# A change to a kernel

A Trainium2 kernel in raw Bass. Each change is traced through the code before it is run; then its result is given, and at the end why.

## The inputs

The reference program's inputs, by name, type and shape:

~~~text
x: float32 [16, 256, 256]
ctx_1024: float32 [16, 256, 256]
L0_attn_w_qkv: float32 [256, 768]
L0_attn_w_o: float32 [256, 256]
L0_xattn_Wq: float32 [256, 256]
L0_xattn_bq: float32 [256]
L0_xattn_Wk: float32 [256, 256]
L0_xattn_bk: float32 [256]
L0_xattn_Wv: float32 [256, 256]
L0_xattn_bv: float32 [256]
L0_xattn_Wo: float32 [256, 256]
L0_xattn_bo: float32 [256]
L0_ffn_w_gate: int32 [768, 256]
L0_ffn_w_up: int32 [768, 256]
L0_ffn_w_down: int32 [256, 768]
~~~

## The kernel

This version passes the check below. Parts that the changes do not touch are left out, as marked.

~~~python
from contextlib import ExitStack
import concourse.bass as bass
from concourse import mybir
P = 128
SEQS, SEQ, D = 16, 256, 256
HEADS, HD = 16, 16
HIDDEN = 768
TT = SEQ // P
DK = D // P
HK = HIDDEN // P
PAIRS = HEADS // 2
SLOT = P // 2
TERMS = 3 * HD
VW = 32
VSTEP = 20
VCOLS = HEADS * VSTEP + VW - VSTEP
EPS = 1e-5
MASKED = -1e30
# ... lines 19 to 21 left out
WEIGHTS = ["sq", "sk", "sv", "so", "cq", "ck", "cv", "co"]
BUFFERS = ("s0", "s1", "c0", "c1")
BLOCKS = {"q": ("hi", "hi", "lo"), "k": ("lo", "hi", "hi")}
BANKS = 3
# ... lines 26 to 31 stand in the diff
WEIGH_AT = {"s": (3, 4, 7, 9), "c": (3, 4, 7, 8)}
PLACES = {
    ("split", "x"): ("s", -12.55), ("project", "sq"): ("s", -10.2), ("project", "sk"): ("s", -5.1), ("value", "sv"): ("s", -2.3),
    ("maxima", "s"): ("s", 7.8), ("normalise", "s", 0): ("s", 20.5), ("normalise", "s", 1): ("s", 20.51), ("turn", "s"): ("s", 21.5),
# ... lines 36 to 42 left out
ELSEWHERE = {
    ("split", "x"): {0: -4.6, 1: -7.55, 2: -8.5, 12: -13.6, 15: -6.6}, ("project", "sq"): {0: -2.3, 1: -5.3, 2: -6.3, 15: -4.5},
    ("project", "sk"): {0: -1.3, 1: -3.3, 2: -4.3, 15: -3.3}, ("value", "sv"): {0: -0.3, 1: -3.3, 15: -2.2},
    ("transpose", "x1"): {0: 24.65, 1: 24.65, 15: 24.65}, ("project", "cq"): {0: 25.7, 1: 25.7, 14: 28.9, 15: 25.7},
    ("transpose", "x2"): {13: 26.65, 14: 26.65, 15: 24.65}, ("gate", "", 0): {13: 28.7, 14: 27.7, 15: 24.7},
    ("up", "", 0): {12: 30.8, 13: 28.75, 14: 27.75, 15: 24.72}, ("gate", "", 1): {12: 30.85, 13: 29.7, 14: 28.7, 15: 24.75},
    ("up", "", 1): {0: 31.55, 13: 29.75, 14: 28.75, 15: 25.75}, ("gate", "", 2): {12: 32.6, 13: 30.7, 14: 29.7, 15: 25.8},
# ... lines 50 to 55 stand in the diff
        at.append((t, len(at), step))
# ... lines 57 to 62 stand in the diff
                put(t0 + pair + 0.1, "scores", kind, n, pair)
                put(t0 + LAG + pair + 0.2, "exps", kind, n, pair)
                if kind == "s":
                    put(t0 + pair + 0.3, "mask", kind, n, pair)
            for w in range(4):
                put(t0 + LAG + WEIGH_AT[kind][w], "weigh", kind, n, w)
    for place, (kind, offset) in PLACES.items():
# ... lines 70 to 80 stand in the diff
STAGE = {(kind, n): stage_of(kind, n) for kind in "sc" for n in range(SEQS)}
BUFFER = {(kind, n): kind + str(n % 2) for kind, n in STAGE}
BUFFER["s", 2], BUFFER["c", SEQS - 2], BUFFER["c", SEQS - 1] = "c1", "s0", "s1"
IN_ORDER = sorted(STAGE, key=STAGE.get)
USED_BEFORE = {}
for at, stage in enumerate(IN_ORDER):
    USED_BEFORE[stage] = next((other for other in reversed(IN_ORDER[:at]) if BUFFER[other] == BUFFER[stage]), None)
def signals(step):
    kind, what, n, i = step
    out = {}
    if kind in BANKED:
        out["made"] = 1
        out[drained_by(step)] = 1
    if kind in ("transpose", "project", "turn", "gate"):
# ... lines 95 to 110 stand in the diff
            out["masked"] = 1
    if kind == "weigh":
        out["summed"] = out["unweighed"] = 1
    if kind == "split":
        out["split"] = 1
        out["loaded_" + what] = 16
    if kind == "norm":
        out["stats"] = out["normed"] = 1
        if what == "y":
            out[f"stored{n % ROWS}"] = 16
        if what == "s":
            out[f"loaded_rows{n % ROWS}"] = 16
    if (kind, what) == ("transpose", "x1"):
        out["residual"] = 1
# ... lines 125 to 153 stand in the diff
    stack = ExitStack()
    with stack:
        def sb(name, shape, dt=f32):
            return stack.enter_context(nc.sbuf_tensor(name, shape, dt))
# ... lines 158 to 161 left out
        ident = sb("ident", [P, P])
# ... lines 163 to 165 left out
        b_vo = sb("b_vo", [P, 2, D])
        half = sb("half", [P, 2])
        stacks = {w + b: sb(f"stack_{w}{b}", [P, PAIRS, SEQ], f32r) for b in BUFFERS for w in "qk"}
        values = {b: sb("values_" + b, [P, TT, VCOLS]) for b in BUFFERS}
        landed = {w: sb("landed_" + w, [P, DK, SEQ]) for w in ("x", "ctx")}
        t_hi = {w: sb("t_hi_" + w, [P, DK, SEQ], f32r) for w in ("x", "ctx", "x1", "x2")}
        t_lo = {w: sb("t_lo_" + w, [P, DK, SEQ], f32r) for w in ("x", "ctx", "x1", "x2")}
        rows = [sb(f"rows{b}", [P, TT, D]) for b in range(ROWS)]
        p_hi = [sb(f"p_hi{b}", [P, 2, SEQ], f32r) for b in range(2)]
        p_lo = [sb(f"p_lo{b}", [P, 2, SEQ], f32r) for b in range(2)]
        probs = sb("probs", [P, PROBS, 2, 2 * SEQ])
        o_un = sb("o_un", [P, 4, SEQ])
        o_tok = sb("o_tok", [P, TT, D])
# ... lines 179 to 185 stand in the diff
        h_lo = sb("h_lo", [P, HK, SEQ], f32r)
        tanh = sb("tanh", [P, 2, SEQ])
        hidden = [sb(f"hidden{b}", [P, 2, SEQ]) for b in range(2)]
        bn = sb("bn", [P, 2, 6])
# ... lines 190 to 205 stand in the diff
        def flat(t):
            return t[:].rearrange("p a b c -> p (a b c)") if len(t.shape) == 4 else t[:].rearrange("p a b -> p (a b)")
        w_hi2, w_lo2 = flat(w_hi), flat(w_lo)
        WCOLS = DK * D
        flat_probs = flat(probs)
# ... lines 211 to 223 stand in the diff
        def token_rows(dram, n):
            return dram.rearrange("(n t p) d -> n p t d", t=TT, p=P)[n]
        def bank_of(step):
# ... lines 227 to 270 stand in the diff
                        row = s * SLOT + TERMS
                        sp.dma_start(stacks["q" + BUFFER[what, n]][row:row + 1, :, :].bitcast(f32),
                                     max_t[s * PAIRS:(s + 1) * PAIRS, :].bitcast(f32)).then_inc(sem[f"max_sent{STAGE[what, n] % 2}"], 16)
                if (kind, what) == ("weigh", "s") and i == 0:
# ... lines 275 to 281 stand in the diff
                    sp.dma_start(token_rows(out, n), rows[n % ROWS][:]).then_inc(sem[f"stored{n % ROWS}"], 16)
            for b in range(ROWS):
                sp.wait_ge(sem[f"stored{b}"], TOTAL[f"stored{b}"])
        @block.tensor
        def _(pe):
            def split_matmuls(dst, lhs, rhs):
                terms = [(l, r, k) for k in range(DK) for l, r in ((lhs[0], rhs[0]), (lhs[1], rhs[0]), (lhs[0], rhs[1]))]
# ... lines 289 to 296 stand in the diff
                    if held:
                        pe.wait_ge(sem[drained_by(held)], AFTER[held, drained_by(held)])
                if kind == "transpose":
                    pe.wait_ge(sem["normed"], AFTER[("norm", {"x1": "s", "x2": "c"}[what], n, 0), "normed"])
                    for k in range(DK):
                        for tt in range(TT):
                            last = nc.tensor.transpose(two(bank)[:, k, tt * P:(tt + 1) * P],
                                                       rows[n % ROWS][:, tt, k * P:(k + 1) * P], ident[:])
                    last.then_inc(sem["made"], 1)
                if kind in ("project", "value"):
                    src = {"s": "x", "c": "ctx"}[what[0]] if what != "cq" else "x1"
                    if src == "x1":
                        pe.wait_ge(sem["drained"], AFTER[("transpose", "x1", n, 0), "drained"])
# ... lines 310 to 316 stand in the diff
                        if kind == "project":
                            last = split_matmuls(two(bank)[:, m, :],
                                                 [lambda k, w_=w_: w_[:, w, k, cols] for w_ in (w_hi, w_lo)],
                                                 [lambda k, t_=t_: t_[src][:, k, :] for t_ in (t_hi, t_lo)])
                        else:
                            last = split_matmuls(two(bank)[:, m, :],
                                                 [lambda k, t_=t_: t_[src][:, k, cols] for t_ in (t_hi, t_lo)],
                                                 [lambda k, w_=w_: w_[:, w, k, :] for w_ in (w_hi, w_lo)])
                    last.then_inc(sem["made"], 1)
                if kind in ("scores", "exps"):
                    q, k = (stacks[w + BUFFER[what, n]] for w in "qk")
                if kind == "scores":
                    if i == 0:
# ... lines 330 to 354 stand in the diff
                if kind == "exps":
# ... lines 356 to 368 stand in the diff
                    v = values[BUFFER[what, n]]
                    if i == 0:
                        made = ("value", what + "v", n, 0)
                        pe.wait_ge(sem[drained_by(made)], AFTER[made, drained_by(made)])
                    ready = "masked" if what == "s" else "exps"
                    pe.wait_ge(sem[ready], AFTER[("exps", what, n, 2 * i + 1), ready])
                    if AHEAD[step, "unweighed"]:
                        pe.wait_ge(sem["unweighed"], AHEAD[step, "unweighed"])
                    for kt in range(TT):
                        first = P if (kt == 1 and what == "s") else 0
                        for c in range(4):
                            head = 4 * i + c
                            weighed = probs[:, PAIR_AT["exps", what, n, 2 * i + c // 2], c % 2, kt * SEQ:(kt + 1) * SEQ - first]
                            last = nc.tensor.matmul(summed[c * VW:(c + 1) * VW, i % 2, first:SEQ],
                                                    v[:, kt, head * VSTEP:head * VSTEP + VW], weighed,
# ... lines 384 to 397 stand in the diff
                    for g in range(4):
                        last = nc.tensor.transpose(bank[:, g * P:(g + 1) * P], o_un[:, g, i * P:(i + 1) * P], ident[:])
                    last.then_inc(sem["made"], 1)
                if kind == "turn":
                    pe.wait_ge(sem["drained"], AFTER[("normalise", what, n, 1), "drained"])
                    for k in range(DK):
                        for tt in range(TT):
                            last = nc.tensor.transpose(two(bank)[:, k, tt * P:(tt + 1) * P], o_tok[:, tt, k * P:(k + 1) * P], ident[:])
                    last.then_inc(sem["made"], 1)
# ... lines 407 to 413 stand in the diff
                        last = split_matmuls(two(bank)[:, m, :],
                                             [lambda k, t_=t_: t_[:, k, tok] for t_ in (o_hi, o_lo)],
                                             [lambda k, w_=w_: w_[:, w, k, :] for w_ in (w_hi, w_lo)])
                    last.then_inc(sem["made"], 1)
# ... lines 418 to 424 stand in the diff
                            for part in (t_hi["x2"], t_lo["x2"]):
                                last = nc.tensor.matmul(two(bank)[:, c, :], gate_up[:, int(kind == "up"), k, h * P:(h + 1) * P], part[:, k, :],
                                                        start=(k == 0 and part is t_hi["x2"]), stop=(k == DK - 1 and part is t_lo["x2"]))
                    last.then_inc(sem["made"], 1)
                if kind == "down":
                    pe.wait_ge(sem["hidden"], AFTER[("up", "", n, KK - 1), "hidden"])
                    for m in range(TT):
                        tok = slice(m * P, (m + 1) * P)
                        for k in range(HK):
                            for part in (h_hi, h_lo):
                                last = nc.tensor.matmul(two(bank)[:, m, :], part[:, k, tok], down_w[:, k, :],
                                                        start=(k == 0 and part is h_hi), stop=(k == HK - 1 and part is h_lo))
# ... lines 437 to 448 stand in the diff
                    act.wait_ge(sem["made"], AFTER[step, "made"])
                    dst = o_hi if kind == "turn" else t_hi[what]
                    nc.scalar.activation(flat(dst), bank, ACT.Identity).then_inc(sem["high"], 1)
                if kind == "project":
                    place = PLACE[step]
                    act.wait_ge(sem["made"], AFTER[step, "made"])
# ... lines 455 to 458 left out
                    dst = p_hi[place % 2]
                    if what[0] == "s":
                        nc.scalar.activation(flat(dst), bank, ACT.Identity).then_inc(sem["high"], 1)
                    else:
                        first = 0 if what == "cq" else 2
# ... lines 464 to 486 stand in the diff
                    if GATE_AT[step]:
                        before = GATES[GATE_AT[step] - 1]
                        act.wait_ge(sem["drained"], AFTER[before, "drained"])
                    nc.scalar.activation(flat(tanh), bank, ACT.Tanh, scale=0.5 * QSCALE).then_inc(sem["high"], 1)
        @block.vector
        def _(dve):
            own = [0]
            def settle(ins):
# ... lines 495 to 511 stand in the diff
                    bank = bank_of(step)
                if kind in ("transpose", "turn"):
                    dve.wait_ge(sem["high"], AFTER[step, "high"])
                    hi, lo = (o_hi, o_lo) if kind == "turn" else (t_hi[what], t_lo[what])
                    nc.vector.tensor_tensor(flat(lo), bank, flat(hi).bitcast(f32), ALU.subtract).then_inc(sem["drained"], 1)
                if kind == "project":
                    dve.wait_ge(sem["high"], AFTER[step, "high"])
                    hi, lo = p_hi[PLACE[step] % 2], p_lo[PLACE[step] % 2]
                    if what[0] == "s":
                        nc.vector.tensor_tensor(flat(lo), bank, flat(hi).bitcast(f32), ALU.subtract).then_inc(sem["drained"], 1)
                    else:
                        first = 0 if what == "cq" else 2
                        for m in range(2):
                            last = nc.vector.scalar_tensor_tensor(out=lo[:, m, :], in0=two(bank)[:, m, :], scalar=b_qk[:, first + m:first + m + 1],
                                                                  in1=hi[:, m, :].bitcast(f32), op0=ALU.add, op1=ALU.subtract)
                        last.then_inc(sem["drained"], 1)
# ... lines 528 to 534 stand in the diff
                                            b_vo[:, 0, :].rearrange("p (h d) -> p h d", h=HEADS).unsqueeze(1).broadcast_to([P, TT, HEADS, HD]),
                                            ALU.add).then_inc(sem["drained"], 1)
                if (kind, what) == ("scores", "c") or kind == "mask":
# ... lines 538 to 556 stand in the diff
                    settle(nc.vector.reciprocal(inv[:, i, :], heads[:, :, HD]))
                    nc.vector.tensor_tensor(o_tok[:, i, :].rearrange("p (h d) -> p h d", d=HD), heads[:, :, 0:HD],
                                            inv[:, i, :].unsqueeze(2).broadcast_to([P, HEADS, HD]), ALU.mult).then_inc(sem["drained"], 1)
                if kind == "output":
                    mine = rows[n % ROWS]
                    dve.wait_ge(sem["made"], AFTER[step, "made"])
# ... lines 563 to 565 left out
                    else:
                        dve.wait_ge(sem["residual"], AFTER[("transpose", "x1", n, 0), "residual"])
                    nc.vector.tensor_tensor(flat(mine), bank, flat(mine), ALU.add).then_inc(sem["drained"], 1)
                if kind == "gate":
                    at = GATE_AT[step]
                    dve.wait_ge(sem["high"], AFTER[step, "high"])
                    if at >= 2:
                        freed = ("up",) + GATES[at - 2][1:]
                        dve.wait_ge(sem["hidden"], AFTER[freed, "hidden"])
                    nc.vector.scalar_tensor_tensor(out=flat(hidden[at % 2]), in0=flat(tanh), scalar=1.0, in1=bank,
                                                   op0=ALU.add, op1=ALU.mult).then_inc(sem["drained"], 1)
                if kind == "up":
                    gate = ("gate",) + step[1:]
                    mine = flat(hidden[GATE_AT[gate] % 2])
                    dve.wait_ge(sem["made"], AFTER[step, "made"])
                    dve.wait_ge(sem["drained"], AFTER[gate, "drained"])
                    nc.vector.tensor_tensor(mine, bank, mine, ALU.mult).then_inc(sem["drained"], 1)
                if kind == "down":
                    mine = flat(rows[n % ROWS])
                    dve.wait_ge(sem["made"], AFTER[step, "made"])
                    nc.vector.scalar_tensor_tensor(out=mine, in0=bank, scalar=0.5 * QSCALE ** 3, in1=mine,
                                                   op0=ALU.mult, op1=ALU.add).then_inc(sem["drained"], 1)
                if kind == "norm":
                    added = ("down", "", n, 0) if what == "y" else ("output", what, n, 0)
                    dve.wait_ge(sem["drained"], AFTER[added, "drained"])
                    nc.vector.bn_stats(bn[:, 0, :], rows[n % ROWS][:, 0, :])
                    settle(nc.vector.bn_stats(bn[:, 1, :], rows[n % ROWS][:, 1, :]))
                    nc.vector.bn_aggr(moments[what][:, 0, :], bn[:, 0, :])
# ... lines 594 to 625 stand in the diff
                    if n:
                        for reader in READERS[what]:
                            done = reader + (n - 1, 0)
                            pool.wait_ge(sem["made"], AFTER[done, "made"])
# ... lines 630 to 638 stand in the diff
                    nc.gpsimd.affine_select(out=blocks, in_=blocks, compare_op=ALU.is_ge, fill=0.0, base=0,
                                            pattern=[[0, 2], [0, 2], [1, P]], channel_multiplier=-1).then_inc(sem["masked"], 1)
                if kind == "up":
                    gate = ("gate",) + step[1:]
                    mine = flat(hidden[GATE_AT[gate] % 2])
                    hi, lo = (t[:, 2 * i:2 * i + 2, :].rearrange("p a b -> p (a b)") for t in (h_hi, h_lo))
                    pool.wait_ge(sem["drained"], AFTER[step, "drained"])
                    if n:
                        down = ("down", "", n - 1, 0)
                        pool.wait_ge(sem["made"], AFTER[down, "made"])
                    settle(nc.gpsimd.tensor_copy(hi, mine))
                    nc.gpsimd.tensor_tensor(lo, mine, hi.bitcast(f32), ALU.subtract).then_inc(sem["hidden"], 1)
                if kind == "norm":
                    mine, mo = rows[n % ROWS], moments[what]
                    pool.wait_ge(sem["stats"], AFTER[step, "stats"])
# ... lines 654 to 659 left out
                    last.then_inc(sem["normed"], 1)
# ... lines 661 to 664 left out
                    pool.wait_ge(sem["made"], AFTER[step, "made"])
                    nc.gpsimd.tensor_tensor(mine[:], mine[:], b_vo[:, 1, :].unsqueeze(1).broadcast_to([P, TT, D]),
                                            ALU.add).then_inc(sem["residual"], 1)
def _constants():
    import numpy as np
    row = np.arange(P)
    mask = np.where(row[None, :] > row[:, None], MASKED, 0.0).astype(np.float32)
    return np.eye(P, dtype=np.float32), mask
# ... lines 673 to 687 left out
    weights = np.stack([rows(m) for m in mats], 1).reshape(P, -1)
    gate_up = np.stack([rows(a["L0_ffn_w_gate"].T), rows(a["L0_ffn_w_up"].T)], 1).reshape(P, -1)
    down = rows(a["L0_ffn_w_down"].T).reshape(P, -1)
    eye, mask = _constants()
    bias_qk = np.concatenate([by_dimension(a["L0_xattn_b" + n]).reshape(2, P).T for n in "qk"], 1)
    bias_vo = np.broadcast_to(np.stack([a["L0_xattn_bv"], a["L0_xattn_bo"]])[None], (P, 2, D))
# ... lines 694 to 706 left out
~~~

## The check

Each version is built for the chip and then run in the instruction-level simulator with its race detector on. The run must end, and the outputs must be finite and agree with the reference within bounds. A version can fail by a data race, a semaphore race, a deadlock, NaN or inf, wrong values, a read of memory that it has not written, or a refusal by the build. The simulator fills memory that was never written with NaN and refuses most reads of bytes that still belong to an earlier tile.

## Change 1, to the kernel above

~~~diff
--- before.py
+++ after.py
@@ -26,6 +26,8 @@
 PROBS = 3
 ROWS = 5
 KK = HK // 2
+LOTS = 8
+CASTS_AT = 6.4
 LAG = 11
 SELF_AT = {0: 0, 1: 8, 2: 16, **{n: 22 + 16 * (n - 2) for n in range(3, SEQS - 1)}, SEQS - 1: 222}
 CROSS_AT = {**{n: 30 + 16 * n for n in range(SEQS - 4)}, 12: 230, 13: 238, 14: 246, 15: 254}
@@ -50,6 +52,7 @@
     ("up", "", 2): {3: 33.9, 13: 31.75, 14: 29.75, 15: 25.85}, ("down", ""): {1: 35.9, 13: 32.9, 14: 30.9, 15: 26.9},
     ("norm", "y"): {13: 32.95, 14: 30.95, 15: 26.95}, ("split", "ctx"): {12: -10.55, 14: -10.4, 15: -10.6}, ("normalise", "s", 0): {14: 20.4},
 }
+LATER = {"act": {}, "dve": {"transpose": 0.62, "project": 0.62, "turn": 0.62, "gate": 0.62, "up": 0.62}, "pool": {}, "sp": {}}
 def schedule():
     at = []
     def put(t, *step):
@@ -57,6 +60,8 @@
     starts = {"s": SELF_AT, "c": CROSS_AT}
     for order, name in enumerate(WEIGHTS):
         put(-9 + order / 10 if order < 3 else -0.2 + order / 100, "prepare", name, 0, 0)
+    for lot in range(LOTS):
+        put(CASTS_AT + lot / 10, "cast", "", lot, 0)
     for kind in "sc":
         for n, t0 in starts[kind].items():
             for pair in range(PAIRS):
@@ -70,11 +75,17 @@
         for n, t0 in starts[kind].items():
             part = place[2] if len(place) == 3 else 0
             put(t0 + ELSEWHERE.get(place, {}).get(n, offset), place[0], place[1], n, part)
-    return [step for _, _, step in sorted(at)]
-STEPS = schedule()
+    orders = {"pe": [step for _, _, step in sorted(at)]}
+    for engine, later in LATER.items():
+        orders[engine] = [step for _, _, step in sorted((t + later.get(step[0], 0), m, step) for t, m, step in at)]
+    return orders
+ORDERS = schedule()
+STEPS = ORDERS["pe"]
 BANKED = ("maxima", "normalise", "turn", "output", "project", "value", "transpose", "gate", "up", "down")
 def drained_by(step):
     return "drained_act" if step[:2] == ("value", "sv") else "drained"
+def prepared_by(weight):
+    return "prepared" if weight in FIRST_WEIGHTS else "prepared_later"
 def stage_of(kind, n):
     begins = sorted([(t, "s", m) for m, t in SELF_AT.items()] + [(t, "c", m) for m, t in CROSS_AT.items()])
     return [b[1:] for b in begins].index((kind, n))
@@ -95,16 +106,10 @@
         out["high"] = 1
     if kind == "project":
         out["stacked_" + what[1] + BUFFER[what[0], n]] = 96
-    if kind == "scores":
-        out["row_max"] = 1
-        if what == "c":
-            out["scores"] = 1
-    if kind == "mask":
-        out["scores"] = 1
+    if kind == "mask" or (kind, what) == ("scores", "c"):
+        out["scores"] = out["row_max"] = 1
     if kind == "maxima":
         out[f"max_sent{STAGE[what, n] % 2}"] = 32
-        if what == "s":
-            out["gathered"] = 1
     if kind == "exps":
         out["logits"] = out["exps"] = 1
         if what == "s":
@@ -125,29 +130,53 @@
     if kind == "up":
         out["hidden"] = 1
     if kind == "prepare":
-        out["prepared"] = 1
+        out["weight_high"] = 1
+        out["prepared" if what in FIRST_WEIGHTS else "prepared_later"] = 1
+    if kind == "cast":
+        out["ffn_made"] = 1
     return out
+FIRST_WEIGHTS = WEIGHTS[:3]
 NAMES = sorted({name for step in STEPS for name in signals(step)})
+RAISED_BY = {"made": "pe", "scores": "pe", "logits": "pe", "summed": "pe", "high": "act", "exps": "act", "unweighed": "act", "drained_act": "act",
+             "weight_high": "act", "drained": "dve", "row_max": "dve", "stats": "dve", "prepared": "dve", "prepared_later": "pool",
+             "masked": "pool", "split": "pool", "normed": "pool", "residual": "pool", "hidden": "pool", "ffn_made": "pool"}
 def marks():
-    after, ahead, total = {}, {}, {name: 0 for name in NAMES}
-    for step in STEPS:
-        for name in NAMES:
+    after, ahead, total = {}, {}, {}
+    for name in NAMES:
+        total[name] = 0
+        for step in ORDERS[RAISED_BY.get(name, "sp")]:
             ahead[step, name] = total[name]
-        for name, by in signals(step).items():
-            total[name] += by
-            after[step, name] = total[name]
+            by = signals(step).get(name, 0)
+            if by:
+                total[name] += by
+                after[step, name] = total[name]
     return after, ahead, total
 AFTER, AHEAD, TOTAL = marks()
 BANK_OF = {step: i % BANKS for i, step in enumerate(s for s in STEPS if s[0] in BANKED)}
 HELD = [s for s in STEPS if s[0] in BANKED]
 HOLDER = {step: HELD[i - BANKS] if i >= BANKS else None for i, step in enumerate(HELD)}
-ONES = {"ks0": 2, "ks1": 4, "kc1": 6, "kc0": 8, "values": 12}
+ONES = 2 * 16 * len(BUFFERS)
 PROJECTS = [s for s in STEPS if s[0] == "project"]
 PLACE = {step: i for i, step in enumerate(PROJECTS)}
 GATES = [s for s in STEPS if s[0] == "gate"]
 GATE_AT = {step: i for i, step in enumerate(GATES)}
 READERS = {"x": (("project", "sq"), ("project", "sk"), ("value", "sv")), "ctx": (("project", "ck"), ("value", "cv"))}
-PAIR_AT = {step: i % PROBS for i, step in enumerate(s for s in STEPS if s[0] == "exps")}
+EXPS = [s for s in STEPS if s[0] == "exps"]
+PAIR_AT = {step: i % PROBS for i, step in enumerate(EXPS)}
+SCORES = [s for s in STEPS if s[0] == "scores"]
+EARLY = sum(STEPS.index(s) < STEPS.index(EXPS[0]) for s in SCORES) - 1
+LATE = sum(STEPS.index(s) < STEPS.index(SCORES[-1]) for s in EXPS)
+SIDE = {step: i % 2 if i < EARLY else 0 for i, step in enumerate(SCORES)}
+SIDE.update({step: (i - LATE) % 2 if i >= LATE else 1 for i, step in enumerate(EXPS)})
+SIDE_USED = {}
+for at, step in enumerate(SCORES):
+    SIDE_USED[step] = next((other for other in reversed(SCORES[:at]) if SIDE[other] == SIDE[step]), None)
+for at, step in enumerate(EXPS):
+    SIDE_USED[step] = next((other for other in reversed(EXPS[:at]) if SIDE[other] == SIDE[step]), None)
+    if SIDE_USED[step] is None:
+        SIDE_USED[step] = next((other for other in reversed(SCORES) if SIDE[other] == SIDE[step]), None)
+def reduced(scores):
+    return ("mask",) + scores[1:] if scores[1] == "s" else scores
 def decoder_layer(nc, x, xt, ctxt, weights, w_gate_up, w_down, bias_qk, bias_vo, ident_in, mask_in, out):
     f32, f32r, bf16, i32 = mybir.dt.float32, mybir.dt.float32r, mybir.dt.bfloat16, mybir.dt.int32
     ALU, ACT, AX = mybir.AluOpType, mybir.ActivationFunctionType, mybir.AxisListType.X
@@ -179,7 +208,6 @@
         o_hi = sb("o_hi", [P, DK, SEQ], f32r)
         o_lo = sb("o_lo", [P, DK, SEQ], f32r)
         row_max = sb("row_max", [P, 2, 3, HEADS])
-        late_max = sb("late_max", [P, 2, HEADS])
         max_t = sb("max_t", [HEADS, SEQ], f32r)
         inv = sb("inv", [P, 2, HEADS])
         h_hi = sb("h_hi", [P, HK, SEQ], f32r)
@@ -190,16 +218,15 @@
         moments = {w: sb("moments_" + w, [P, TT, 2]) for w in ("s", "c", "y")}
         minus, ve, rstd, shift = (sb(name, [P, TT]) for name in ("minus", "ve", "rstd", "shift"))
         general = stack.enter_context(nc.psum_tensor("general", [P, BANKS, 512], f32))
-        score = stack.enter_context(nc.psum_tensor("score", [P, 2, 512], f32))
-        logit = stack.enter_context(nc.psum_tensor("logit", [P, 2, 512], f32))
+        sides = [stack.enter_context(nc.psum_tensor(name, [P, 2, 512], f32)) for name in ("score", "logit")]
         summed = stack.enter_context(nc.psum_tensor("summed", [P, 2, SEQ], f32))
         sem = {name: stack.enter_context(nc.semaphore(name)) for name in NAMES}
-        lots = WEIGHTS + ["small", "bias_vo", "mask"] + [f"ffn{n}" for n in range(8)]
+        lots = WEIGHTS + ["small", "bias_vo", "mask"] + [f"ffn{n}" for n in range(LOTS)]
         arrived = {name: stack.enter_context(nc.semaphore("arrived_" + name)) for name in lots}
-        weight_high = stack.enter_context(nc.semaphore("weight_high"))
         consts_made = stack.enter_context(nc.semaphore("consts_made"))
+        ones_set = stack.enter_context(nc.semaphore("ones_set"))
         ones_made = stack.enter_context(nc.semaphore("ones_made"))
-        ffn_made = stack.enter_context(nc.semaphore("ffn_made"))
+        values_made = stack.enter_context(nc.semaphore("values_made"))
         dve_own = stack.enter_context(nc.semaphore("dve_own"))
         pool_own = stack.enter_context(nc.semaphore("pool_own"))
         block = stack.enter_context(nc.Block())
@@ -211,13 +238,13 @@
         weight_lot = {w: flat_probs[:, i * WCOLS:(i + 1) * WCOLS] for i, w in enumerate(WEIGHTS[:6])}
         weight_lot["cv"], weight_lot["co"] = flat(hidden[0]), flat(hidden[1])
         gu, dn = flat(gate_up), flat(down_w)
-        FFN_LOTS = [(flat(rows[1]), w_gate_up[:, 0:512], gu[:, 0:512]),
+        FFN_LOTS = [(flat(rows[0]), w_down[:, 512:1024], dn[:, 512:1024]),
+                    (flat(o_un), w_gate_up[:, 2048:3072], gu[:, 2048:3072]),
+                    (flat(o_tok), w_down[:, 0:512], dn[:, 0:512]),
+                    (flat(rows[1]), w_gate_up[:, 0:512], gu[:, 0:512]),
                     (flat(rows[2]), w_gate_up[:, 512:1024], gu[:, 512:1024]),
                     (flat(rows[3]), w_gate_up[:, 1024:1536], gu[:, 1024:1536]),
                     (flat(rows[4]), w_gate_up[:, 1536:2048], gu[:, 1536:2048]),
-                    (flat(o_un), w_gate_up[:, 2048:3072], gu[:, 2048:3072]),
-                    (flat(o_tok), w_down[:, 0:512], dn[:, 0:512]),
-                    (flat(rows[0]), w_down[:, 512:1024], dn[:, 512:1024]),
                     (flat(tanh), w_down[:, 1024:1536], dn[:, 1024:1536])]
         def feature_rows(dram, n):
             return dram.rearrange("(n p) c -> n p c", p=P)[n]
@@ -227,44 +254,52 @@
             return general[:, BANK_OF[step], :]
         def two(bank):
             return bank.rearrange("p (a b) -> p a b", a=2)
+        def landing(eng, what, n):
+            eng.dma_start(flat(landed[what]), feature_rows({"x": xt, "ctx": ctxt}[what], n)).then_inc(sem["loaded_" + what], 16)
         @block.sync
         def _(sp):
-            def landing(what, n):
-                sp.dma_start(flat(landed[what]), feature_rows({"x": xt, "ctx": ctxt}[what], n)).then_inc(sem["loaded_" + what], 16)
-            sp.dma_start(weight_lot["sq"], weights[:, 0:WCOLS]).then_inc(arrived["sq"], 16)
-            landing("x", 0)
-            for i, w in enumerate(WEIGHTS[1:3]):
-                sp.dma_start(weight_lot[w], weights[:, (i + 1) * WCOLS:(i + 2) * WCOLS]).then_inc(arrived[w], 16)
+            def weight(w):
+                at = WEIGHTS.index(w) * WCOLS
+                sp.dma_start(weight_lot[w], weights[:, at:at + WCOLS]).then_inc(arrived[w], 16)
+            weight("sq")
+            weight("sk")
             sp.dma_start(ident[:], ident_in).then_inc(arrived["small"], 16)
             sp.dma_start(b_qk[:], bias_qk).then_inc(arrived["small"], 16)
             sp.dma_start(tanh[:, 0, 0:P], mask_in).then_inc(arrived["mask"], 16)
-            for i, w in enumerate(WEIGHTS[3:]):
-                sp.dma_start(weight_lot[w], weights[:, (i + 3) * WCOLS:(i + 4) * WCOLS]).then_inc(arrived[w], 16)
-            sp.dma_start(b_vo[:], bias_vo).then_inc(arrived["bias_vo"], 16)
-            landing("ctx", 0)
-            for n, (lot, src, _) in enumerate(FFN_LOTS):
-                if n == len(FFN_LOTS) - 1:
-                    sp.wait_ge(consts_made, 1)
-                sp.dma_start(lot.bitcast(i32), src).then_inc(arrived[f"ffn{n}"], 16)
-            for step in STEPS:
+            for w in WEIGHTS[3:]:
+                weight(w)
+            for step in ORDERS["sp"]:
                 kind, what, n, i = step
                 if kind == "split" and n + 1 < SEQS:
                     sp.wait_ge(sem["split"], AFTER[step, "split"])
-                    landing(what, n + 1)
+                    landing(sp, what, n + 1)
                 if kind == "project":
-                    sp.wait_ge(sem["drained"], AFTER[step, "drained"])
                     place, b = PLACE[step] % 2, what[1] + BUFFER[what[0], n]
                     user = USED_BEFORE[what[0], n]
                     if user:
                         sp.wait_ge(sem["logits"], AFTER[("exps",) + user + (PAIRS - 1,), "logits"])
-                    elif what[1] == "k":
-                        sp.wait_ge(ones_made, ONES[b])
-                    for s in range(2):
-                        for blk, part in enumerate(BLOCKS[what[1]]):
-                            row = s * SLOT + blk * HD
-                            src = {"hi": p_hi, "lo": p_lo}[part][place]
-                            sp.dma_start(stacks[b][row:row + HD, :, :].bitcast(f32),
-                                         src[:, s, :].bitcast(f32)).then_inc(sem["stacked_" + b], 16)
+                    for part, tile, ready in (("hi", p_hi, "high"), ("lo", p_lo, "drained")):
+                        sp.wait_ge(sem[ready], AFTER[step, ready])
+                        for s in range(2):
+                            for blk in range(3):
+                                if BLOCKS[what[1]][blk] != part or (n, s, part) == (0, 1, "hi"):
+                                    continue
+                                row = s * SLOT + blk * HD
+                                sp.dma_start(stacks[b][row:row + HD, :, :].bitcast(f32),
+                                             tile[place][:, s, :].bitcast(f32)).then_inc(sem["stacked_" + b], 16)
+                if step == ("project", "sk", 0, 0):
+                    sp.wait_ge(ones_set, 1)
+                    for b in BUFFERS:
+                        for s in range(2):
+                            row = s * SLOT + TERMS
+                            sp.dma_start(stacks["k" + b][row:row + 1, :, :].bitcast(f32),
+                                         max_t[0:PAIRS, :].bitcast(f32)).then_inc(ones_made, 16)
+                    landing(sp, "ctx", 0)
+                    for m, (lot, src, _) in enumerate(FFN_LOTS):
+                        if m == len(FFN_LOTS) - 1:
+                            sp.wait_ge(consts_made, 1)
+                        sp.dma_start(lot.bitcast(i32), src).then_inc(arrived[f"ffn{m}"], 16)
+                    sp.dma_start(b_vo[:], bias_vo).then_inc(arrived["bias_vo"], 16)
                 if kind == "maxima":
                     sp.wait_ge(sem["drained"], AFTER[step, "drained"])
                     for s in range(2):
@@ -275,7 +310,7 @@
                     if n >= ROWS:
                         sp.wait_ge(sem[f"stored{n % ROWS}"], AFTER[("norm", "y", n - ROWS, 0), f"stored{n % ROWS}"])
                     else:
-                        sp.wait_ge(ffn_made, 1)
+                        sp.wait_ge(sem["ffn_made"], TOTAL["ffn_made"])
                     sp.dma_start(rows[n % ROWS][:], token_rows(x, n)).then_inc(sem[f"loaded_rows{n % ROWS}"], 16)
                 if (kind, what) == ("norm", "y"):
                     sp.wait_ge(sem["normed"], AFTER[step, "normed"])
@@ -289,8 +324,15 @@
                 for m, (l, r, k) in enumerate(terms):
                     last = nc.tensor.matmul(dst, l(k), r(k), start=(m == 0), stop=(m == len(terms) - 1))
                 return last
-            for step in STEPS:
+            for step in ORDERS["pe"]:
                 kind, what, n, i = step
+                if kind in ("scores", "mask", "exps"):
+                    side = sides[SIDE[("scores" if kind == "mask" else kind,) + step[1:]]]
+                    used = SIDE_USED.get(step)
+                    if used and used[0] == "scores":
+                        pe.wait_ge(sem["row_max"], AFTER[reduced(used), "row_max"])
+                    if used and used[0] == "exps":
+                        pe.wait_ge(sem["exps"], AFTER[used, "exps"])
                 if kind in BANKED:
                     bank = bank_of(step)
                     held = HOLDER[step]
@@ -310,7 +352,8 @@
                     else:
                         pe.wait_ge(sem["split"], AFTER[("split", src, n, 0), "split"])
                     if n == 0:
-                        pe.wait_ge(sem["prepared"], AFTER[("prepare", what, 0, 0), "prepared"])
+                        made = prepared_by(what)
+                        pe.wait_ge(sem[made], AFTER[("prepare", what, 0, 0), made])
                     w = WEIGHTS.index(what)
                     for m in range(2):
                         cols = slice(m * P, (m + 1) * P)
@@ -330,25 +373,23 @@
                         for w in "qk":
                             name = "stacked_" + w + BUFFER[what, n]
                             pe.wait_ge(sem[name], AFTER[("project", what + w, n, 0), name])
-                    if AHEAD[step, "row_max"]:
-                        pe.wait_ge(sem["row_max"], AHEAD[step, "row_max"])
                     for qt in range(TT):
                         for s in range(2):
                             part = slice(s * SLOT, s * SLOT + TERMS)
                             queries = q[part, i, qt * P:(qt + 1) * P]
                             if what == "c":
-                                last = nc.tensor.matmul(two(score[:, s, :])[:, qt, :], queries, k[part, i, :], start=True, stop=True)
+                                last = nc.tensor.matmul(two(side[:, s, :])[:, qt, :], queries, k[part, i, :], start=True, stop=True)
                             elif qt == 0:
-                                nc.tensor.matmul(score[:, s, 0:P], queries, k[part, i, 0:P], start=True, stop=False, skip_group_check=True)
+                                nc.tensor.matmul(side[:, s, 0:P], queries, k[part, i, 0:P], start=True, stop=False, skip_group_check=True)
                             else:
-                                nc.tensor.matmul(score[:, s, P:3 * P], queries, k[part, i, :], start=False, stop=False, skip_group_check=True)
+                                nc.tensor.matmul(side[:, s, P:3 * P], queries, k[part, i, :], start=False, stop=False, skip_group_check=True)
                     if what == "c":
                         last.then_inc(sem["scores"], 1)
                 if kind == "mask":
                     if (n, i) == (0, 0):
                         pe.wait_ge(consts_made, 1)
                     for s in range(2):
-                        diagonal = score[:, s, :].rearrange("p (a b c) -> p a b c", a=2, b=2)[:, :, 0, :]
+                        diagonal = side[:, s, :].rearrange("p (a b c) -> p a b c", a=2, b=2)[:, :, 0, :]
                         last = nc.tensor.matmul(diagonal, ident_bf[:], causal[:].unsqueeze(1).broadcast_to([P, 2, P]),
                                                 start=False, stop=True, skip_group_check=True)
                     last.then_inc(sem["scores"], 1)
@@ -356,13 +397,12 @@
                     if i == 0:
                         name = f"max_sent{STAGE[what, n] % 2}"
                         pe.wait_ge(sem[name], AFTER[("maxima", what, n, 0), name])
-                    if AHEAD[step, "exps"]:
-                        pe.wait_ge(sem["exps"], AHEAD[step, "exps"])
+                        pe.wait_ge(ones_made, ONES)
                     for kt in range(TT):
                         for s in range(2):
                             part = slice(s * SLOT, s * SLOT + TERMS + 1)
                             first = P if (kt == 1 and what == "s") else 0
-                            last = nc.tensor.matmul(logit[:, s, kt * SEQ:(kt + 1) * SEQ - first], k[part, i, kt * P:(kt + 1) * P],
+                            last = nc.tensor.matmul(side[:, s, kt * SEQ:(kt + 1) * SEQ - first], k[part, i, kt * P:(kt + 1) * P],
                                                     q[part, i, first:SEQ], start=True, stop=True)
                     last.then_inc(sem["logits"], 1)
                 if kind == "weigh":
@@ -384,14 +424,10 @@
                                                     start=(kt == 0), stop=(kt == 1), skip_group_check=True)
                     last.then_inc(sem["summed"], 1)
                 if kind == "maxima":
-                    if what == "s":
-                        pe.wait_ge(sem["gathered"], AFTER[step, "gathered"])
-                    else:
-                        pe.wait_ge(sem["row_max"], AFTER[("scores", what, n, PAIRS - 1), "row_max"])
+                    pe.wait_ge(sem["row_max"], AFTER[reduced(("scores", what, n, PAIRS - 1)), "row_max"])
                     par = STAGE[what, n] % 2
-                    for qt in range(TT):
-                        src = late_max[:, par, :] if (what == "s" and qt == 1) else row_max[:, par, qt, :]
-                        last = nc.tensor.transpose(bank[0:HEADS, qt * P:(qt + 1) * P], src, ident[:])
+                    for place, part in enumerate((0, 1) if what == "c" else (0, 1, 0, 2)):
+                        last = nc.tensor.transpose(bank[0:HEADS, place * P:(place + 1) * P], row_max[:, par, part, :], ident[:])
                     last.then_inc(sem["made"], 1)
                 if kind == "normalise":
                     pe.wait_ge(sem["unweighed"], AFTER[("weigh", what, n, 3), "unweighed"])
@@ -407,7 +443,8 @@
                 if kind == "output":
                     pe.wait_ge(sem["drained"], AFTER[("turn", what, n, 0), "drained"])
                     if n == 0:
-                        pe.wait_ge(sem["prepared"], AFTER[("prepare", what + "o", 0, 0), "prepared"])
+                        made = prepared_by(what + "o")
+                        pe.wait_ge(sem[made], AFTER[("prepare", what + "o", 0, 0), made])
                     w = WEIGHTS.index(what + "o")
                     for m in range(TT):
                         tok = slice(m * P, (m + 1) * P)
@@ -418,7 +455,7 @@
                 if kind in ("gate", "up"):
                     pe.wait_ge(sem["drained"], AFTER[("transpose", "x2", n, 0), "drained"])
                     if n == 0:
-                        pe.wait_ge(ffn_made, 1)
+                        pe.wait_ge(sem["ffn_made"], TOTAL["ffn_made"])
                     for c in range(2):
                         h = 2 * i + c
                         for k in range(DK):
@@ -437,12 +474,15 @@
                     last.then_inc(sem["made"], 1)
         @block.scalar
         def _(act):
-            for step in STEPS:
+            landing(nc.scalar, "x", 0)
+            at = WEIGHTS.index("sv") * WCOLS
+            nc.scalar.dma_start(weight_lot["sv"], weights[:, at:at + WCOLS]).then_inc(arrived["sv"], 16)
+            for step in ORDERS["act"]:
                 kind, what, n, i = step
                 if kind == "prepare":
                     w = WEIGHTS.index(what)
                     act.wait_ge(arrived[what], 16)
-                    nc.scalar.copy(w_hi2[:, w * WCOLS:(w + 1) * WCOLS], weight_lot[what]).then_inc(weight_high, 1)
+                    nc.scalar.copy(w_hi2[:, w * WCOLS:(w + 1) * WCOLS], weight_lot[what]).then_inc(sem["weight_high"], 1)
                 if kind in BANKED:
                     bank = bank_of(step)
                 if kind in ("transpose", "turn"):
@@ -464,23 +504,32 @@
                         nc.scalar.activation(dst[:, 0, :], two(bank)[:, 0, :], ACT.Identity, bias=b_qk[:, first:first + 1])
                         nc.scalar.activation(dst[:, 1, :], two(bank)[:, 1, :], ACT.Identity,
                                              bias=b_qk[:, first + 1:first + 2]).then_inc(sem["high"], 1)
+                    if n == 0:
+                        act.wait_ge(sem["high"], AFTER[step, "high"])
+                        b = what[1] + BUFFER[what[0], n]
+                        for blk in range(3):
+                            if BLOCKS[what[1]][blk] == "hi":
+                                row = SLOT + blk * HD
+                                nc.scalar.dma_start(stacks[b][row:row + HD, :, :].bitcast(f32),
+                                                    dst[:, 1, :].bitcast(f32)).then_inc(sem["stacked_" + b], 16)
                 if (kind, what) == ("value", "sv"):
                     act.wait_ge(sem["made"], AFTER[step, "made"])
                     if n == 0:
-                        act.wait_ge(ones_made, ONES["values"])
+                        act.wait_ge(values_made, 1)
                     nc.scalar.copy(values[BUFFER["s", n]][:, :, 0:HEADS * VSTEP].rearrange("p t (h c) -> p t h c", c=VSTEP)[:, :, :, 0:HD],
                                    bank.rearrange("p (t h d) -> p t h d", t=TT, h=HEADS)).then_inc(sem["drained_act"], 1)
                 if kind == "weigh":
                     act.wait_ge(sem["summed"], AFTER[step, "summed"])
                     if (what, n, i) == ("s", 0, 0):
-                        act.wait_ge(ffn_made, 1)
+                        act.wait_ge(sem["ffn_made"], TOTAL["ffn_made"])
                     nc.scalar.copy(o_un[:, i, :], summed[:, i % 2, :]).then_inc(sem["unweighed"], 1)
                 if kind == "exps":
                     width = 2 * SEQ if what == "c" else SEQ + P
                     act.wait_ge(sem["logits"], AFTER[step, "logits"])
                     if (what, n, i) == ("s", 0, 0):
-                        act.wait_ge(sem["prepared"], TOTAL["prepared"])
-                    nc.scalar.activation(probs[:, PAIR_AT[step], :, 0:width], logit[:, :, 0:width], ACT.Exp,
+                        for made in ("prepared", "prepared_later"):
+                            act.wait_ge(sem[made], TOTAL[made])
+                    nc.scalar.activation(probs[:, PAIR_AT[step], :, 0:width], sides[SIDE[step]][:, :, 0:width], ACT.Exp,
                                          scale=CROSS_SCALE if what == "c" else SELF_SCALE).then_inc(sem["exps"], 1)
                 if kind == "gate":
                     act.wait_ge(sem["made"], AFTER[step, "made"])
@@ -495,17 +544,17 @@
                 own[0] += 1
                 ins.then_inc(dve_own, 1)
                 dve.wait_ge(dve_own, own[0])
-            for step in STEPS:
+            for step in ORDERS["dve"]:
                 kind, what, n, i = step
-                if step == ("scores", "s", 0, 0):
+                if step == ("project", "sq", 0, 0):
                     dve.wait_ge(arrived["small"], 32)
                     nc.vector.tensor_copy(ident_bf[:], ident[:])
                     dve.wait_ge(arrived["mask"], 16)
                     nc.vector.tensor_copy(causal[:], tanh[:, 0, 0:P]).then_inc(consts_made, 1)
-                if kind == "prepare":
+                if kind == "prepare" and what in FIRST_WEIGHTS:
                     w = WEIGHTS.index(what)
                     part = slice(w * WCOLS, (w + 1) * WCOLS)
-                    dve.wait_ge(weight_high, AFTER[step, "prepared"])
+                    dve.wait_ge(sem["weight_high"], AFTER[step, "weight_high"])
                     nc.vector.tensor_tensor(w_lo2[:, part], weight_lot[what], w_hi2[:, part].bitcast(f32),
                                             ALU.subtract).then_inc(sem["prepared"], 1)
                 if kind in BANKED:
@@ -528,7 +577,7 @@
                 if (kind, what) == ("value", "cv"):
                     dve.wait_ge(sem["made"], AFTER[step, "made"])
                     if n == 0:
-                        dve.wait_ge(ones_made, ONES["values"])
+                        dve.wait_ge(values_made, 1)
                         dve.wait_ge(arrived["bias_vo"], 16)
                     nc.vector.tensor_tensor(values[BUFFER["c", n]][:, :, 0:HEADS * VSTEP].rearrange("p t (h c) -> p t h c", c=VSTEP)[:, :, :, 0:HD],
                                             bank.rearrange("p (t h d) -> p t h d", t=TT, h=HEADS),
@@ -538,19 +587,20 @@
                     parts = 2 if what == "c" else 3
                     dve.wait_ge(sem["scores"], AFTER[step, "scores"])
                     dst = row_max[:, STAGE[what, n] % 2, 0:parts, :].rearrange("p q (s t) -> p s q t", s=2)[:, :, :, i]
-                    src = score[:, :, 0:512 if what == "c" else 3 * P].rearrange("p s (q k) -> p s q k", q=parts)
+                    src = sides[SIDE[("scores",) + step[1:]]][:, :, 0:512 if what == "c" else 3 * P].rearrange("p s (q k) -> p s q k", q=parts)
                     nc.vector.tensor_reduce(dst, src, AX, ALU.max, negate=True).then_inc(sem["row_max"], 1)
                 if kind == "maxima":
                     par = STAGE[what, n] % 2
-                    if what == "s":
-                        dve.wait_ge(sem["row_max"], AFTER[("scores", what, n, PAIRS - 1), "row_max"])
-                        nc.vector.tensor_tensor(late_max[:, par, :], row_max[:, par, 1, :], row_max[:, par, 2, :],
-                                                ALU.min).then_inc(sem["gathered"], 1)
                     dve.wait_ge(sem["made"], AFTER[step, "made"])
                     sent = f"max_sent{1 - par}"
                     if AHEAD[step, sent]:
                         dve.wait_ge(sem[sent], AHEAD[step, sent])
-                    nc.vector.tensor_copy(max_t[:], bank[0:HEADS, 0:SEQ]).then_inc(sem["drained"], 1)
+                    else:
+                        dve.wait_ge(ones_made, ONES)
+                    if what == "c":
+                        nc.vector.tensor_copy(max_t[:], bank[0:HEADS, 0:SEQ]).then_inc(sem["drained"], 1)
+                    else:
+                        nc.vector.tensor_reduce(max_t[:], bank[0:HEADS, :].rearrange("p (a q) -> p q a", a=2), AX, ALU.min).then_inc(sem["drained"], 1)
                 if kind == "normalise":
                     heads = bank.rearrange("p (h c) -> p h c", c=VW)
                     dve.wait_ge(sem["made"], AFTER[step, "made"])
@@ -594,32 +644,19 @@
                     nc.vector.bn_aggr(moments[what][:, 1, :], bn[:, 1, :]).then_inc(sem["stats"], 1)
         @block.gpsimd
         def _(pool):
-            own, ones_done = [0], [0]
+            own = [0]
             def settle(ins):
                 own[0] += 1
                 ins.then_inc(pool_own, 1)
                 pool.wait_ge(pool_own, own[0])
-            def ones(b):
-                for row in (SLOT // 2, SLOT + SLOT // 2):
-                    if ones_done[0]:
-                        pool.wait_ge(ones_made, ones_done[0])
-                    nc.gpsimd.memset(stacks[b][row:row + SLOT // 2, :, :].bitcast(f32), 1.0).then_inc(ones_made, 1)
-                    ones_done[0] += 1
-                pool.wait_ge(ones_made, ones_done[0])
-            def constants():
-                for b in ("ks1", "kc1", "kc0"):
-                    ones(b)
-                for b in BUFFERS:
-                    settle(nc.gpsimd.memset(values[b][:], 0.0))
-                    nc.gpsimd.memset(values[b][:, :, 0:HEADS * VSTEP].rearrange("p t (h c) -> p t h c", c=VSTEP)[:, :, :, HD:HD + 1],
-                                     1.0).then_inc(ones_made, 1)
-                for m, (lot, _, dst) in enumerate(FFN_LOTS):
-                    pool.wait_ge(arrived[f"ffn{m}"], 16)
-                    last = nc.gpsimd.tensor_copy(dst, lot.bitcast(i32))
-                last.then_inc(ffn_made, 1)
             settle(nc.gpsimd.memset(half[:], -0.5))
-            ones("ks0")
-            for step in STEPS:
+            nc.gpsimd.memset(max_t[:].bitcast(f32), 1.0).then_inc(ones_set, 1)
+            pool.wait_ge(ones_set, 1)
+            for b in BUFFERS:
+                settle(nc.gpsimd.memset(values[b][:], 0.0))
+                last = nc.gpsimd.memset(values[b][:, :, 0:HEADS * VSTEP].rearrange("p t (h c) -> p t h c", c=VSTEP)[:, :, :, HD:HD + 1], 1.0)
+            last.then_inc(values_made, 1)
+            for step in ORDERS["pool"]:
                 kind, what, n, i = step
                 if kind == "split":
                     pool.wait_ge(sem["loaded_" + what], AFTER[step, "loaded_" + what])
@@ -630,9 +667,16 @@
                     settle(nc.gpsimd.tensor_copy(flat(t_hi[what]), flat(landed[what])))
                     nc.gpsimd.tensor_tensor(flat(t_lo[what]), flat(landed[what]), flat(t_hi[what]).bitcast(f32),
                                             ALU.subtract).then_inc(sem["split"], 1)
-                    if (what, n) == ("x", 0):
-                        pool.wait_ge(sem["split"], AFTER[step, "split"])
-                        constants()
+                if kind == "prepare" and what not in FIRST_WEIGHTS:
+                    w = WEIGHTS.index(what)
+                    part = slice(w * WCOLS, (w + 1) * WCOLS)
+                    pool.wait_ge(sem["weight_high"], AFTER[step, "weight_high"])
+                    nc.gpsimd.tensor_tensor(w_lo2[:, part], weight_lot[what], w_hi2[:, part].bitcast(f32),
+                                            ALU.subtract).then_inc(sem["prepared_later"], 1)
+                if kind == "cast":
+                    lot, _, dst = FFN_LOTS[n]
+                    pool.wait_ge(arrived[f"ffn{n}"], 16)
+                    nc.gpsimd.tensor_copy(dst, lot.bitcast(i32)).then_inc(sem["ffn_made"], 1)
                 if kind == "exps" and what == "s":
                     pool.wait_ge(sem["exps"], AFTER[step, "exps"])
                     blocks = probs[:, PAIR_AT[step], :, :].rearrange("p s (a b) -> p s a b", a=2)[:, :, :, 0:P]
~~~

### Trace

1. The hunks in order.
 - LOTS, CASTS_AT and LATER; `schedule` now returns one order per engine, and dve has five kinds moved by 0.62.
 - `signals`/`marks`: row_max moves to mask for "s", "gathered" goes, prepared splits in two, and weight_high and ffn_made join NAMES.
 - ONES is now 2·16·4 = 128. SIDE and SIDE_USED replace the fixed score/logit PSUM pairs. late_max goes.
 - FFN_LOTS is reordered. sp and act share the first loads. Ones rows are DMAed from max_t. Hi blocks leave before lo, and act sends slot 1's hi blocks for n = 0.
 - pe, act, dve and pool get matching waits. maxima transposes four parts and dve min-reduces them. Pool prepares five weights and does the casts as steps.

2. Ones rows. Pool runs `nc.gpsimd.memset(max_t[:].bitcast(f32), 1.0).then_inc(ones_set, 1)`. At ("project","sk",0,0) sp waits ones_set and copies `max_t[0:PAIRS, :]` to rows 48 and 112 of four k stacks: 8 DMAs × 16 = 128. The exps matmuls read rows s·64 to s·64+48, which is 49 rows. The old memset covered rows 32 to 63, but only row 48 of those is not refilled by the three 16-row blocks. Does dve overwrite max_t too early? The first maxima has par 0 and AHEAD of max_sent1 = 0, so the else branch `dve.wait_ge(ones_made, ONES)` runs. The second has AHEAD of max_sent0 = 32. Each pe stage also waits 128 before exps. The full count covers all eight DMAs, as the Trainium skill (DMA: Bandwidth & Descriptors) demands of completion counts.

3. Stacked counts. For q and n = 0, sp sends 3 blocks of slot 0 plus the lo block of slot 1, and act sends two hi blocks: 6·16 = 96. For k it is again 3 + 1 + 2. The skip test `(n, s, part) == (0, 1, "hi")` and act's `if n == 0` match for sq, sk, cq and ck. Act first waits `sem["high"]` at its own step, so p_hi has landed. Buffers s0 and c0 have no earlier user for n = 0, so act needs no logits wait. Scores wait for the whole 96. Reuse of p_hi two places later is guarded, if at all, in omitted lines 455 to 458.

4. Sides. First exps is at 11.2; scores before it are 8 of s0 and 8.1, 9.1, 10.1, 11.1 of s1, so 12, and EARLY = 11. Scores 0 to 10 alternate, 11 onward take side 0, exps take side 1. Does exps 0 overwrite unread scores? Its SIDE_USED falls back to the last side-1 score, index 9, and pe waits row_max of that mask. Score 11 waits for 10 in the same way. At the end, the last score is at 254 + 7.1 = 261.1; the exps at 261.2 is number LATE, side 0, and falls back to that last score. The next takes side 1 after exps LATE−1. Act and dve read through the same SIDE table. Masks stand at pair+0.3, before the next score, and stages occupy disjoint eights (0, 8, 16, 30, 38, ... 222, 230 to 254), so no scores open a group on a half-masked bank. PSUM stays at 3+4+1 banks.

5. Row maxima. For "s" pe places parts (0, 1, 0, 2) at columns 0, 128, 256, 384. The view `p (a q) -> p q a` pairs (part 0, part 0) and (part 1, part 2); min of negated maxima gives the first 128 queries part 0 and the rest the joint maximum. That is what late_max held. For "c" only parts 0 and 1 are used and copied. row_max is raised by the dve reduce at mask for "s" and at scores for "c", and pe waits `reduced(("scores", what, n, PAIRS - 1))`, whose key exists. The reduce has one PSUM input and a 4-byte SBUF output, legal on VectorE. Is the f32r output a low-precision accumulation? The operation is min, which accumulates no rounding; the Trainium skill does not say what the builder checks there.

6. Weights. FIRST_WEIGHTS is sq, sk, sv, on dve; so, cq, ck, cv, co go to Pool. weight_high is counted in act's order, so Pool's wait for "so" is 4. Act loads sv itself and sp's `WEIGHTS[3:]` skips it, so each lot arrives once. Lots lie in probs and hidden. The first exps waits both totals, 3 and 5, before act writes probs. dve writes hidden only after act's gate high, which follows that wait.

7. Feed-forward lots. sp issues them after sk 0, the last one after consts_made, because tanh held the mask. Eight casts raise ffn_made to 8; rows loads, o_un writes and gate/up wait TOTAL = 8. o_tok is written after normalise is made, behind unweighed. Does Pool block? Casts stand at 6.4 to 7.1; sp reaches their loads at −1.3, with nothing there that waits on Pool later than its early memsets and split. That is closed by order.

8. Values. The last ones memset carries values_made; all belong to Pool, each core working its own partitions in order. Act waits at sv n = 0, dve at cv n = 0, before any other buffer is written.

9. The moved dve order. Can pe and dve wait on each other? A cycle needs dve to meet an undelayed step whose pe side needs a delayed one. up 2 to down: 13 gives 31.75+0.62 = 32.37 < 32.9; 14 gives 30.37 < 30.9; 15 gives 26.47 < 26.9. sk 0 lands at −0.68, before scores at 0.1. turn s lands at 22.12; output's place is in omitted lines. Pool's exps may sit behind an up it waits on: weigh 1 at t0+15 needs exps at t0+14.2, and the delay reaches at most 14.82, still before 15. Act at gate 1 of n = 15 waits gate 0, and dve reaches it at 25.32 with no undelayed work needing act. Gates and ups move together, so their mutual order holds.

10. Counting under the reorder. `marks` walks the raising engine's order per name, so AFTER of drained follows dve's real order, made follows pe's, high follows act's. Names outside RAISED_BY take sp's order; loaded, stacked, max_sent and stored steps keep pe's order there. HOLDER waits use these AFTER values, so each bank is released by its own drain.

11. Weighing. No count, region or wait traced above fails. The remaining risks are the omitted PLACES offsets against 0.62 and the builder's view of the f32r min reduce. The riskiest new access is dve's overwrite of max_t while sp copies ones from it, and `dve.wait_ge(ones_made, ONES)` closes it. The forecast is a pass.

Verdict before the run: it passes the check (chance of passing: 77 in 100).

### Result

The version passed the check.

## Why change 1 passed

A near version deadlocked:

~~~text
DeadlockException: Deadlock detected!
simulate(): machine quiescent with 23 timeline(s) still parked — deadlock:
  core 0 I-10607: parked on SemWait { wait: SyncWait { sync_type: semaphore, id: 123, ant_name: Some("scores"), wait_mode: sem_ge_imm, wait_value: Some(12), wait_reg: None }, receive_overhead_ns: 7 }
  core 0 I-1060: parked on SemWait { wait: SyncWait { sync_type: semaphore, id: 122, ant_name: Some("row_max"), wait_mode: sem_ge_imm, wait_value: Some(12), wait_reg: None }, receive_overhead_ns: 12 }
[cut]
~~~

From that version to this one:

~~~diff
--- before.py
+++ after.py
@@ -165,5 +165,5 @@
 PAIR_AT = {step: i % PROBS for i, step in enumerate(EXPS)}
 SCORES = [s for s in STEPS if s[0] == "scores"]
-EARLY = sum(STEPS.index(s) < STEPS.index(EXPS[0]) for s in SCORES)
+EARLY = sum(STEPS.index(s) < STEPS.index(EXPS[0]) for s in SCORES) - 1
 LATE = sum(STEPS.index(s) < STEPS.index(SCORES[-1]) for s in EXPS)
 SIDE = {step: i % 2 if i < EARLY else 0 for i, step in enumerate(SCORES)}
~~~

It holds because exps 0 waits for a reduction whose mask PE has already issued. The decisive line is `EARLY = ... - 1`. PE runs exps 0 at 0 + 11 + 0 + 0.2 = 11.2. Twelve scores come before it, at 0.1 to 7.1 and 8.1 to 11.1, so EARLY is 11. Index 11 then goes to side 0, and the last score on side 1 is index 9. Its mask stands at 9.3, so the row_max value 10 that exps 0 waits for is reachable.

In the near version EARLY is 12. Index 11 lands on side 1, and exps 0 falls back to it through `reversed(SCORES)`. Its reduction follows its mask at 8 + 3 + 0.3 = 11.3, which PE issues after exps 0. PE waits for row_max 12. DVE, at that mask step, waits for scores 12, which only `last.then_inc(sem["scores"], 1)` in the same PE mask step raises.

The message shows these two waits, "scores" at 12 and "row_max" at 12. It names no engines; likely they are DVE's and PE's. The rule comes from the code: each engine runs its instructions in list order, so a wait cannot be met by a later step of the same engine.

On a chip. No chip run of this version is shown, and a pass in the simulator leaves that open.

The trace in hindsight. The forecast was right. Step 4 decided it, with correct numbers: 12 scores, EARLY 11, fallback to index 9. It tested masks only against "before the next score". It did not test exps 0 at 11.2 against the masks, 9.3 for index 9 and 11.3 for index 11, which is the margin that `- 1` buys. Step 11 ranked the max_t overwrite riskiest instead.

Step 2 is false in "only row 48 of those is not refilled": blocks fill rows 0 to 47, so rows 48 to 63 are not refilled, and only row 48 of them is read.

Step 3 (p_hi reuse) and step 9 (output's place) leaned on left-out lines. The pass settles, for this build and simulator, the f32r min reduce and the 0.62 shifts.

To carry over. When score and exponent steps come to share PSUM sides, take the step that first crosses from one use to the other, and check that whatever step of its own engine the increment it waits for depends on, through the other engine's wait, is issued earlier in that engine's order, counting separate steps such as a mask.
